# A change to a kernel

A Trainium2 kernel in Tile for eight cores. Each change is traced through the code before it is run; then its result is given, and at the end why.

## The inputs

From the reference program:

~~~python
kernel_name = 'mk_prb_d1_jaxref_r8_314585'
~~~

The reference program's inputs, by name, type and shape, before any split over the cores:

~~~text
L0_attn_x: bfloat16 [4, 1024, 256]
L0_attn_W_kvd: bfloat16 [256, 64]
L0_attn_b_kvd: bfloat16 [64]
L0_attn_W_ku: bfloat16 [64, 2048]
L0_attn_b_ku: bfloat16 [2048]
L0_attn_W_vu: bfloat16 [64, 2048]
L0_attn_b_vu: bfloat16 [2048]
L0_attn_W_kr: bfloat16 [64, 1024]
L0_attn_b_kr: bfloat16 [1024]
L0_attn_W_qd: bfloat16 [256, 192]
L0_attn_b_qd: bfloat16 [192]
L0_attn_W_qu: bfloat16 [192, 2048]
L0_attn_b_qu: bfloat16 [2048]
L0_attn_W_qr: bfloat16 [192, 1024]
L0_attn_b_qr: bfloat16 [1024]
L0_attn_W_o: bfloat16 [2048, 256]
L0_attn_b_o: bfloat16 [256]
L0_ffn_weight: bfloat16 [256, 256]
L0_ffn_bias: bfloat16 [256]
~~~

## The kernel

This version passes the check below.

~~~python
import numpy as np
import concourse.bass as bass
import concourse.tile as tile
from concourse import mybir
F32 = mybir.dt.float32
F16 = mybir.dt.float16
BF = mybir.dt.bfloat16
I32 = mybir.dt.int32
ACT = mybir.ActivationFunctionType
ALU = mybir.AluOpType
AX = mybir.AxisListType
PSUM = bass.MemoryType.PSUM
ALL = [list(range(8))]
def input_shard_spec():
    hb = "hbm"
    return {
        "L0_attn_x": (("core_a", "core_b"), None, None),
        "L0_attn_W_ku": (None, hb),
        "L0_attn_b_ku": (hb,),
        "L0_attn_W_vu": (None, hb),
        "L0_attn_b_vu": (hb,),
        "L0_attn_W_kr": (None, hb),
        "L0_attn_b_kr": (hb,),
        "L0_attn_W_qu": (None, hb),
        "L0_attn_b_qu": (hb,),
        "L0_attn_W_qr": (None, hb),
        "L0_attn_b_qr": (hb,),
        "L0_attn_W_o": (hb, None),
    }
def _tables():
    inv = 1.0 / 10000.0 ** (np.arange(0, 64, 2) / 64.0)
    ang = inv[:, None] * np.arange(1024)[None, :]
    c, s = np.cos(ang), np.sin(ang)
    cos = np.concatenate([c, c, c, c], 0).astype(np.float16)
    sin = np.concatenate([-s, s, -s, s], 0).astype(np.float16)
    return np.stack([cos, sin], 1)
def kernel(tc, ins, outs):
    nc = tc.nc
    g = lambda n: ins["L0_attn_" + n]
    out = outs[0]
    sc = float(1.0 / np.sqrt(192.0))
    ET = mybir.EngineType
    tabs_d = nc.inline_tensor(_tables(), name="ropetab")
    perm_d = nc.inline_tensor(np.eye(128, dtype=np.float16)[np.arange(128) ^ 32], name="perm")
    with (
        tc.tile_pool(name="cst", bufs=1) as cst,
        tc.tile_pool(name="wrk", bufs=2) as wrk,
        tc.tile_pool(name="pp", bufs=3) as pp,
        tc.tile_pool(name="psS", bufs=1, space=PSUM) as psS,
    ):
        S_, A_, V_, G_, T_ = nc.sync, nc.scalar, nc.vector, nc.gpsimd, nc.tensor
        PS = psS.tile([128, 8, 512], F32, name="PS")
        SS = [PS[:, 2 * j:2 * j + 2, :].rearrange("p b k -> p (b k)") for j in range(2)]
        cz = PS[:, 7, :]
        ring = [0]
        def mb():
            ring[0] ^= 1
            return PS[:, 4 + ring[0], :]
        def v3(ap, k, dt=F32):
            return ap.bitcast(dt).rearrange("p (b k) -> p b k", k=k)
        def c4(n=4):
            return v3(cz[:, 0:65 * n], 65)
        xr = g("x")[0].rearrange("(t p) c -> p t c", p=128)
        xt = [cst.tile([128, 4, 256], BF, name=f"xt{h}") for h in range(2)]
        permt = cst.tile([128, 128], F16, name="permt")
        idt = cst.tile([128, 128], F16, name="idt")
        wcat = cst.tile([128, 2, 256], BF, name="wcat")
        wkv = cst.tile([128, 1024], BF, name="wkv")
        wqua = cst.tile([128, 1024], BF, name="wqua")
        wqub = cst.tile([64, 1024], BF, name="wqub")
        browa = cst.tile([10, 128], BF, name="browa")
        browb = cst.tile([16, 128], BF, name="browb")
        wq1 = cst.tile([128, 512], BF, name="wq1")
        wq2 = cst.tile([128, 512], BF, name="wq2")
        wkr = cst.tile([128, 512], BF, name="wkr")
        tabs = cst.tile([128, 2, 1024], F16, name="tabs")
        wo = cst.tile([128, 8, 256], BF, name="wo")
        wf = cst.tile([128, 2, 256], BF, name="wf")
        bo = cst.tile([128, 2, 256], BF, name="bo")
        row = lambda ap, p=128: ap.rearrange("(t p) -> t p", p=p)
        S_.dma_start(xt[0][:, 0:2, :], xr[:, 0:2, :])
        A_.dma_start(xt[0][:, 2:4, :], xr[:, 2:4, :])
        A_.dma_start(permt[:], perm_d[:, :])
        A_.preload_act_table(ACT.Sqrt)
        S_.dma_start(wqua[:], g("W_qu")[0:128, :])
        S_.dma_start(wkv[0:64, :], g("W_ku")[:, :])
        S_.dma_start(wkv[64:128, :], g("W_vu")[:, :])
        S_.dma_start(wcat[:, :, 0:192], g("W_qd").rearrange("(k p) c -> p k c", p=128))
        S_.dma_start(wcat[:, :, 192:256], g("W_kvd").rearrange("(k p) c -> p k c", p=128))
        S_.dma_start(wqub[:], g("W_qu")[128:192, :])
        V_.memset(idt[:].bitcast(F32), 0.0)
        warm = cst.tile([128, 512], F16, name="warm")
        V_.memset(warm[:].bitcast(F32), 0.0)
        for _ in range(8):
            T_.matmul(PS[:, 6, :], warm[:, 0:128], warm[:], start=True, stop=True)
        G_.affine_select(idt[:], idt[:], pattern=[[-1, 128]], compare_op=ALU.not_equal, fill=1.0, base=0,
                         channel_multiplier=1)
        G_.dma_start(browa[0:1, :], row(g("b_qd")[0:128]))
        G_.dma_start(browa[1:2, 0:64], row(g("b_qd")[128:192], 64))
        G_.dma_start(browa[1:2, 64:128], row(g("b_kvd"), 64))
        G_.dma_start(browa[6:10, :], row(g("b_kr")))
        G_.dma_start(browa[2:6, :], row(g("b_qr")))
        G_.dma_start(browb[0:8, :], row(g("b_qu")))
        G_.dma_start(browb[8:16, :], row(g("b_vu")))
        S_.dma_start(xt[1][:], xr[:, 4:8, :])
        S_.dma_start(wkr[64:128, :], g("W_kr")[:, :])
        S_.dma_start(wq1[:], g("W_qr")[0:128, :])
        S_.dma_start(wq2[0:64, :], g("W_qr")[128:192, :])
        S_.dma_start(tabs[:, :, 0:512], tabs_d[:, :, 0:512])
        S_.dma_start(tabs[:, :, 512:1024], tabs_d[:, :, 512:1024])
        id16, perm = idt[:], permt[:]
        idb = cst.tile([128, 128], BF, name="idb")
        cmask = cst.tile([128, 128], BF, name="cmask")
        mhalf = cst.tile([128, 4], F32, name="mhalf")
        a1 = cst.tile([128, 4, 2, 64], F16, name="a1")
        a2 = cst.tile([128, 4, 2, 64], F16, name="a2")
        xnT = [cst.tile([128, 2, 512], F16, name=f"xnT{h}") for h in range(2)]
        m0 = [cst.tile([128, 512], F16, name=f"m0_{h}") for h in range(2)]
        m1 = [cst.tile([128, 512], F16, name=f"m1_{h}") for h in range(2)]
        KQ = [cst.tile([128, 8, 2, 512], F16, name=f"KQ{h}") for h in range(2)]
        Vt = [cst.tile([128, 4, 65], F16, name=f"Vt{h}") for h in range(2)]
        bT = cst.tile([128, 10], F32, name="bT")
        bTh = cst.tile([128, 16], BF, name="bTh")
        bqr = cst.tile([128, 4], F32, name="bqr")
        wkvT = cst.tile([128, 8, 128], BF, name="wkvT")
        wquTa = cst.tile([128, 8, 128], BF, name="wquTa")
        wquTb = cst.tile([128, 8, 64], BF, name="wquTb")
        lb = cst.tile([128, 4], F32, name="lb")
        Mt = cst.tile([128, 4, 256], F16, name="Mt")
        bwT = cst.tile([128, 2, 256], F16, name="bwT")
        bsum = cst.tile([128, 256], F32, name="bsum")
        bias2 = cst.tile([128, 256], F32, name="bias2")
        xb = [cst.tile([128, 4, 256], F32, name=f"xb{h}") for h in range(2)]
        a1v = a1[:].rearrange("p t e k -> p t (e k)")
        a2v = a2[:].rearrange("p t e k -> p t (e k)")
        eps = cst.tile([128, 1], F32, name="eps")
        V_.memset(eps[:], 1e-5)
        V_.memset(mhalf[:], -0.5)
        V_.memset(wq2[64:128, :].bitcast(F32), 0.0)
        V_.memset(wkr[0:64, :].bitcast(F32), 0.0)
        V_.memset(a2[64:128].rearrange("p a b c -> p (a b c)").bitcast(F32), 0.0)
        V_.memset(cmask[:], 0.0)
        for h in range(2):
            V_.memset(Vt[h][:, :, 64:65], 1.0)
        class LN:
            def __init__(s, h):
                s.h = h
            def stats(s, lo, hi):
                if lo == 0:
                    s.st = wrk.tile([128, 4, 6], F32, name="st")
                for t in range(lo, hi):
                    V_.bn_stats(s.st[:, t, :], xt[s.h][:, t, :])
            def rstd(s):
                s.mv = wrk.tile([128, 4, 2], F32, name="mv")
                for t in range(4):
                    V_.bn_aggr(s.mv[:, t, :], s.st[:, t, :])
                ve = wrk.tile([128, 4], F32, name="ve")
                s.rs = wrk.tile([128, 4], F32, name="rs")
                if s.h == 0:
                    A_.activation(ve[:], s.mv[:, :, 1], ACT.Sqrt, bias=eps[:])
                    V_.reciprocal(s.rs[:], ve[:])
                    A_.preload_act_table(ACT.Exp)
                    return
                V_.tensor_scalar_add(ve[:], s.mv[:, :, 1], 1e-5)
                G_.tensor_tensor(s.rs[:], ve[:], mhalf[:], op=ALU.pow)
            def scale(s, eng, lo=0, hi=4):
                if lo == 0:
                    s.xn = wrk.tile([128, 4, 256], F16, name="xn")
                for t in range(lo, hi):
                    eng.tensor_scalar(s.xn[:, t, :], xt[s.h][:, t, :], s.mv[:, t, 0:1], s.rs[:, t:t + 1],
                                     op0=ALU.subtract, op1=ALU.mult)
            def tr(s):
                px = v3(mb(), 512, F16)
                for t in range(4):
                    for k in range(2):
                        T_.transpose(px[:, k, t * 128:(t + 1) * 128], s.xn[:, t, k * 128:(k + 1) * 128], id16)
                V_.tensor_copy(xnT[s.h][:], px)
        def proj(h, m):
            pq = mb()
            for k in range(2):
                T_.matmul(pq, wcat[:, k, m * 128:(m + 1) * 128], xnT[h][:, k, :], start=(k == 0), stop=(k == 1))
            if m == 1:
                if h == 0:
                    V_.tensor_scalar_add(m1[h][:], pq, bT[:, 1:2])
                else:
                    A_.activation(m1[h][:], pq, ACT.Identity, bias=bT[:, 1:2])
                KTv = KQ[h][:, :, 0, :].rearrange("p (t e) s -> p t e s", e=2)
                src = m1[h][64:128, :].unsqueeze(1).broadcast_to([64, 4, 512])
                S_.dma_start(KTv[64:128, :, 0, :], src)
                S_.dma_start(KTv[0:64, :, 1, :], src)
            else:
                A_.activation(m0[h][:], pq, ACT.Identity, bias=bT[:, 0:1])
        def vals(h, b):
            pv = v3(b[:, 0:256], 128, F16)
            for b in range(4):
                T_.transpose(pv[:, b, :], m1[h][:, b * 128:(b + 1) * 128], id16)
            V_.tensor_copy(Vt[h][:, :, 0:64], pv[:, :, 64:128])
        class Prep:
            def __init__(s, h, t):
                s.h, s.t = h, t
                s.cs = slice(t * 128, (t + 1) * 128)
                tb = tabs[:, :, h * 512:(h + 1) * 512].unsqueeze(2).broadcast_to([128, 2, 2, 512])
                s.cos, s.sin = tb[:, 0], tb[:, 1]
            def key(s):
                s.r = wrk.tile([128, 2, 512], F16, name="raw", bufs=4)
                p = mb()
                T_.matmul(p, wkr[:, s.cs], m1[s.h][:], start=True, stop=True)
                A_.activation(s.r[:, 0, :], p, ACT.Identity, bias=bT[:, 6 + s.t:7 + s.t])
            def qry(s, first=False, p=None, swap=True):
                p = mb() if p is None else p
                T_.matmul(p, wq1[:, s.cs], m0[s.h][:], start=True, stop=False)
                T_.matmul(p, wq2[:, s.cs], m1[s.h][:], start=False, stop=True)
                if first:
                    V_.tensor_scalar(s.r[:, 1, :], p, sc, bqr[:, s.t:s.t + 1], op0=ALU.mult, op1=ALU.add)
                else:
                    A_.activation(s.r[:, 1, :], p, ACT.Identity, bias=bqr[:, s.t:s.t + 1], scale=sc)
                s.w = wrk.tile([128, 2, 512], F16, name="sw", bufs=4)
                s.rc = wrk.tile([128, 2, 512], F16, name="rc", bufs=4)
                if not first:
                    G_.tensor_mul(s.rc[:], s.r[:], s.cos)
                if swap and not first:
                    for a, b in ((0, 32), (32, 0), (64, 96), (96, 64)):
                        S_.dma_start(s.w[a:a + 32], s.r[b:b + 32])
            def lat(s, direct, pl=None):
                pl = mb() if pl is None else pl
                T_.matmul(pl, a1v[:, s.t], m0[s.h][:], start=True, stop=False)
                T_.matmul(pl, a2v[:, s.t], m1[s.h][:], start=False, stop=True)
                o, e = KQ[s.h][0:64, 2 * s.t + 1, 1, :], KQ[s.h][64:128, 2 * s.t, 1, :]
                if direct:
                    A_.activation(e, pl[64:128], ACT.Identity, bias=lb[64:128, s.t:s.t + 1], scale=sc)
                    A_.activation(o, pl[0:64], ACT.Identity, bias=lb[0:64, s.t:s.t + 1], scale=sc)
                else:
                    tmp = wrk.tile([128, 512], F16, name="lat")
                    A_.activation(tmp[:], pl, ACT.Identity, bias=lb[:, s.t:s.t + 1], scale=sc)
                    S_.dma_start(o, tmp[0:64])
                    S_.dma_start(e, tmp[64:128])
            def fast(s):
                pw = SS[1].rearrange("p (j k) -> p j k", j=2)
                for j in range(2):
                    T_.matmul(pw[:, j, :], perm, s.r[:, j, :], start=True, stop=True)
                V_.tensor_mul(s.rc[:], s.r[:], s.cos)
                V_.tensor_scalar_mul(lb[:], cz[:, 16:20], sc)
                V_.tensor_mul(s.w[:], pw, s.sin)
            def swap(s, banks):
                for j, p in enumerate(banks):
                    T_.matmul(p, perm, s.r[:, j, :], start=True, stop=True)
                    V_.tensor_mul(s.w[:, j, :], p, s.sin[:, j, :])
            def rope(s, direct, eng, swe=None):
                (swe or eng).tensor_mul(s.w[:], s.w[:], s.sin)
                s.add(direct, eng)
            def add(s, direct, eng):
                e, o = KQ[s.h][0:64, 2 * s.t, :, :], KQ[s.h][64:128, 2 * s.t + 1, :, :]
                if direct:
                    V_.tensor_add(e, s.rc[0:64], s.w[0:64])
                    eng.tensor_add(o, s.rc[64:128], s.w[64:128])
                else:
                    ra = wrk.tile([128, 2, 512], F16, name="ra")
                    eng.tensor_add(ra[:], s.rc[:], s.w[:])
                    S_.dma_start(e, ra[0:64])
                    S_.dma_start(o, ra[64:128])
        def outw(j):
            pm = v3(mb(), 256)
            for h in range(4 * j, 4 * j + 4):
                t, e = h // 2 - 2 * j, h % 2
                T_.matmul(pm[e * 64:(e + 1) * 64, t, :], wkvT[:, h, 64:128], wo[:, h, :], start=True, stop=True)
            A_.copy(Mt[:, 2 * j:2 * j + 2, :], pm)
        def outb():
            pb = mb()[:, 0:256]
            for h in range(8):
                T_.matmul(pb, bTh[:, 8 + h:9 + h].broadcast_to([128, 128]), wo[:, h, :],
                          start=(h == 0), stop=(h == 7))
            V_.scalar_tensor_tensor(bias2[:], pb, 2.0, bsum[:], op0=ALU.mult, op1=ALU.add)
        def resid(h):
            G_.tensor_add(xb[h][:], xt[h][:], bias2[:].unsqueeze(1).broadcast_to([128, 4, 256]))
        bwn = cst.tile([128, 2, 256], F16, name="bwn")
        def ffnw():
            al = cst.tile([128, 2], F32, name="al")
            V_.tensor_reduce(al[:], wf[:], axis=AX.X, op=ALU.add, apply_absolute_value=True)
            V_.tensor_scalar_mul(al[:], al[:], 1.0 / 512.0)
            G_.tensor_scalar(bwn[:], wf[:], 0.0, 2.0, op0=ALU.is_ge, op1=ALU.mult)
            for t in range(2):
                G_.tensor_scalar(bwn[:, t, :], bwn[:, t, :], 1.0, al[:, t:t + 1], op0=ALU.subtract, op1=ALU.mult)
        def ffnt():
            p = v3(mb()[:, 0:256], 256, F16)
            for k in range(2):
                for t in range(2):
                    T_.transpose(p[:, k, t * 128:(t + 1) * 128], bwn[:, t, k * 128:(k + 1) * 128], id16)
            V_.tensor_copy(bwT[:], p)
        every = [cst.tile([128, 8, 256], BF, name=f"ev{i}") for i in range(8)]
        mine = [cst.tile([128, 256], BF, name=f"mi{i}") for i in range(8)]
        cn = [cst.tile([128, 8, 64], F16, name=f"cn{i}") for i in range(8)]
        units = []
        class Unit:
            def __init__(s, *parts):
                s.parts, s.nh, s.n, o = [], 0, 0, 0
                for i, heads in parts:
                    heads = list(heads)
                    nk = 128 * (i + 1)
                    st = 512 if i == 2 else nk
                    s.parts.append((i, heads, o, st, nk, s.nh, s.n))
                    o += st * len(heads)
                    s.nh += len(heads)
                    s.n += (i + 1) * len(heads)
                s.i, s.heads = s.parts[0][0], s.parts[0][1]
            def score(s, i, h, dst, lo, hi):
                hf, ii = i // 4, i % 4
                q = KQ[hf][:, h, 1, ii * 128:(ii + 1) * 128]
                cuts = [lo] + [c for c in (512,) if lo < c < hi] + [hi]
                for a, b in zip(cuts, cuts[1:]):
                    diag = b == 128 * (i + 1)
                    T_.matmul(dst[:, a - lo:b - lo], q, KQ[a // 512][:, h, 0, a % 512:a % 512 + b - a],
                              start=True, stop=not diag)
                    if diag:
                        T_.matmul(dst[:, b - lo - 128:b - lo], idb[:], cmask[:], start=False, stop=True)
            def scores(s):
                s.S = SS[s.b]
                for i, heads, o, st, nk, e0, b0 in s.parts:
                    for h in heads:
                        s.score(i, h, s.S[:, o:o + nk], 0, nk)
                        o += st
            def half(s, j):
                w, b = s.n * 64, s.bk[j]
                j = sorted(s.bk).index(b)
                s.score(s.i, s.heads[0], PS[:, b, 0:w], j * w, j * w + w)
            def whole(s):
                a, b = sorted(s.bk)
                if b == a + 1:
                    return [PS[:, a:b + 1, 0:s.n * 64]]
                return [PS[:, j:j + 1, 0:s.n * 64] for j in (a, b)]
            def rowmax(s):
                s.nm = wrk.tile([128, 8], F32, name="nm", bufs=4)
                if s.bk:
                    w = s.whole()
                    for j, v in enumerate(w):
                        V_.tensor_reduce(s.nm[:, j:j + 1], v, axis=AX.XY, op=ALU.max, negate=True)
                    if len(w) > 1:
                        V_.tensor_tensor(s.nm[:, 0:1], s.nm[:, 0:1], s.nm[:, 1:2], op=ALU.min)
                    return
                for i, heads, o, st, nk, e0, b0 in s.parts:
                    n = len(heads)
                    v = s.S[:, o:o + n * st].rearrange("p (e k) -> p e k", k=st)[:, :, 0:nk]
                    V_.tensor_reduce(s.nm[:, e0:e0 + n], v, axis=AX.X, op=ALU.max, negate=True)
            def exp(s):
                s.P = pp.tile([128, 8, 128], F16, name="P")
                if s.bk:
                    w = s.whole()
                    P = s.P[:, 0:s.n, :].rearrange("p b k -> p (b k)").rearrange("p (v j k) -> p v j k", v=len(w),
                                                                                 k=s.n * 64)
                    for j, v in enumerate(w):
                        A_.activation(P[:, j], v, ACT.Exp, bias=s.nm[:, 0:1])
                    return
                for i, heads, o, st, nk, e0, b0 in s.parts:
                    for e in range(len(heads)):
                        A_.activation(s.P[:, b0:b0 + i + 1, :].rearrange("p b k -> p (b k)"), s.S[:, o:o + nk],
                                      ACT.Exp, bias=s.nm[:, e0 + e:e0 + e + 1])
                        o, b0 = o + st, b0 + i + 1
            def tr(s, split, tiles):
                tiles = [t() for t in tiles]
                m = (s.n + (s is units[-1])) // 2 if split else 5 * s.n // 8
                s.Tp = [(tiles[0], 0, m), (tiles[-1], m, s.n)]
                for Tp, lo, hi in s.Tp:
                    for b in range(lo, hi):
                        T_.transpose(Tp[:, b, :], s.P[:, b, :], id16)
            def copy(s):
                s.PT = pp.tile([128, 8, 128], F16, name="PT")
                for (Tp, lo, hi), f in zip(s.Tp, (V_.tensor_copy, A_.copy)):
                    f(s.PT[:, lo:hi, :], Tp[:, lo:hi, :])
            def pv(s, ctx, c0):
                for i, heads, o, st, nk, e0, b0 in s.parts:
                    for e in range(len(heads)):
                        for b in range(i + 1):
                            T_.matmul(ctx[:, c0, :], s.PT[:, b0 + b, :], Vt[b // 4][:, b % 4, :],
                                      start=(b == 0), stop=(b == i))
                        c0, b0 = c0 + 1, b0 + i + 1
        def norm(ctx, dsts):
            lo, hi = dsts[0][0], dsts[-1][1]
            rl = wrk.tile([128, 4], F32, name="rl", bufs=4)
            V_.reciprocal(rl[:, lo:hi], ctx[:, lo:hi, 64])
            def mul():
                for a, b, dst in dsts:
                    V_.tensor_mul(dst, ctx[:, a:b, 0:64],
                                  rl[:, a:b].unsqueeze(2).broadcast_to([128, b - a, 64]))
            return mul
        class Out:
            def __init__(s, cc, i):
                s.cc, s.i, s.hf, s.ii = cc, i, i // 4, i % 4
            po = cz[:, 256:512]
            def ffn(s):
                for k in range(2):
                    T_.matmul(s.po, xnT[s.hf][:, k, s.ii * 128:(s.ii + 1) * 128], bwT[:, k, :],
                              start=(k == 0), stop=False)
            def tr(s, lo=0, hi=4, tile=None):
                s.pt = tile() if tile else v3(s.po, 128, F16)
                cnf = cn[s.i][:].rearrange("p h k -> p (h k)")
                for t in range(lo, hi):
                    T_.transpose(s.pt[:, t, :], cnf[:, t * 128:(t + 1) * 128], id16)
            def evac(s, lo=0, hi=4, eng=None):
                if lo == 0:
                    s.cT = wrk.tile([128, 4, 128], F16, name="cT")
                (eng or A_.copy)(s.cT[:, lo:hi, :], s.pt[:, lo:hi, :])
            def mm(s, lo=0, hi=4):
                for t in range(lo, hi):
                    T_.matmul(s.po, s.cT[:, t, :], Mt[:, t, :], start=False, stop=(t == 3))
            def send(s):
                i, cc = s.i, s.cc
                V_.scalar_tensor_tensor(mine[i][:], xb[s.hf][:, s.ii, :], 0.5, s.po, op0=ALU.mult, op1=ALU.add)
                cc.remote_dma_broadcast_einops(every[i][:], mine[i][:], remote_sem=cc.sems[i],
                                               repeat="R p f -> S p R f")
            def fin(s, last=False):
                i, cc = s.i, s.cc
                cc.wait_inc(cc.sems[i], 16, acquire=[every[i][:]])
                o = wrk.tile([128, 4, 256], BF, name="o")
                ev = every[i][:].rearrange("p (b e) c -> p b e c", e=2)
                dst = out[:, i * 128:(i + 1) * 128, :].rearrange("b p c -> p b c")
                for eng, q, lo, hi in ((V_, S_, 0, 2), (V_, A_, 2, 4)) if last else ((G_, S_, 0, 4),):
                    eng.tensor_add(o[:, lo:hi], ev[:, lo:hi, 0, :], ev[:, lo:hi, 1, :])
                    q.dma_start(dst[:, lo:hi], o[:, lo:hi])
        def body(cc):
            L0, L1 = LN(0), LN(1)
            V_.tensor_copy(idb[:], id16)
            L0.stats(0, 4)
            L0.rstd()
            G_.affine_select(cmask[:], cmask[:], pattern=[[-1, 128]], compare_op=ALU.is_ge,
                             fill=-1.0e9, base=0, channel_multiplier=1)
            G_.dma_start(wo[:], g("W_o").rearrange("(h d) c -> d h c", d=128))
            G_.dma_start(wf[:], ins["L0_ffn_weight"].rearrange("(t p) c -> p t c", p=128))
            G_.dma_start(bo[:, 0, :], g("b_o")[:].partition_broadcast(128))
            G_.dma_start(bo[:, 1, :], ins["L0_ffn_bias"][:].partition_broadcast(128))
            G_.tensor_add(bsum[:], bo[:, 0, :], bo[:, 1, :])
            def wtr(src, dst, n, b, copy):
                p = PS[:, b, :].bitcast(BF)[:, 0:8 * n].rearrange("p (h k) -> p h k", k=n)
                for h in range(8):
                    T_.transpose(p[:, h, :], src[:, h * 128:(h + 1) * 128], idb[0:n, 0:n])
                copy(dst[:], p)
            def btr(src, n, dst):
                p = cz[:, 0:n // 2].bitcast(BF)
                T_.transpose(p, src[:], idb[0:n, 0:n])
                V_.tensor_copy(dst[:], p)
            L0.scale(V_)
            wtr(wqua, wquTa, 128, 0, A_.copy)
            L0.tr()
            wtr(wkv, wkvT, 128, 2, A_.copy)
            btr(browa, 10, bT)
            btr(browb, 16, bTh)
            V_.tensor_scalar_mul(bqr[:], bT[:, 2:6], sc)
            proj(0, 1)
            proj(0, 0)
            wtr(wqub, wquTb, 64, 3, V_.tensor_copy)
            pr = {(h, t): Prep(h, t) for h in range(2) for t in range(4)}
            q, q2 = pr[0, 0], pr[0, 1]
            L1.stats(0, 2)
            q.key()
            q.qry(first=True)
            pa = SS[0].rearrange("p (j t e k) -> p j t e k", j=2, t=4, e=2)
            pl = cz[:, 16:20]
            for h in range(8):
                T_.matmul(pa[:, 0, h // 2, 1 - h % 2, :], wquTa[:, h, :], wkvT[:, h, 0:64], start=True, stop=True)
            for h in range(8):
                T_.matmul(pa[0:64, 1, h // 2, 1 - h % 2, :], wquTb[:, h, :], wkvT[:, h, 0:64], start=True, stop=True)
            for h in range(8):
                e = 1 - h % 2
                T_.matmul(pl[e * 64:(e + 1) * 64, h // 2:h // 2 + 1], wkvT[:, h, 0:64], bTh[:, h:h + 1],
                          start=True, stop=True)
            A_.copy(a1[:], pa[:, 0])
            A_.copy(a2[0:64], pa[0:64, 1])
            q.fast()
            q.lat(True)
            q2.key()
            q2.qry(p=cz, swap=False)
            q2.lat(False, PS[:, 6, :])
            q.add(True, V_)
            for t in range(4):
                hs = [2 * t, 2 * t + 1]
                units[len(units):] = [Unit((3, hs)), Unit((2, hs)), Unit((1, hs), (0, hs))]
            n1 = len(units)
            K0 = n1 + 2
            order = (5, 6, 7, 4)
            for i, hs in ((5, (0, 1, 2, 3)), (6, (0, 1, 2, 3)), (5, (4, 5, 6, 7)), (6, (4, 5, 6, 7)),
                          (7, range(8)), (4, range(8))):
                units[len(units):] = [Unit((i, [h])) for h in hs]
            N = len(units)
            for k in range(N):
                units[k].b, j = k % 2, 2 * (k - K0)
                units[k].bk = (j % 5, (j + 1) % 5) if k >= K0 + 2 else None
            done = {i: max(k for k in range(N) if units[k].i == i) for i in order}
            nop = lambda: (lambda: None)
            xy, zz, pe, md = [], {}, {}, {}
            K = lambda h, t: (lambda: pr[h, t].key())
            Q = lambda h, t: (lambda: pr[h, t].qry())
            L = lambda h, t: (lambda: pr[h, t].lat(False))
            R = lambda h, t, d, e: (lambda: pr[h, t].rope(d, e))
            P = lambda h, t: [K(h, t), Q(h, t), L(h, t)]
            early = {0: [L(0, 2), K(0, 3)], 1: [Q(0, 3), L(0, 3)]}
            xy += [lambda: outw(0), lambda: outw(1), lambda: proj(1, 1), lambda: proj(1, 0), K(1, 0), Q(1, 0), L(1, 0)]
            xy += [lambda: vals(1, mb())] + P(1, 1) + P(1, 2) + P(1, 3) + [outb, ffnt]
            zz = {0: [lambda: pr[0, 1].add(True, V_), lambda: vals(0, cz)],
                  2: [R(0, 2, False, V_), L1.tr], 3: [ffnw],
                   11: [R(1, 2, False, G_)], 12: [R(1, 3, False, G_)],
                  10: [lambda: resid(0)], 18: [lambda: resid(1)]}
            yy = {8: [R(1, 0, False, V_)], 9: [R(1, 1, False, V_)],3: [lambda: pr[0, 3].rope(False, G_, V_)]}
            outs_ = {i: Out(cc, i) for i in range(8)}
            def at(n, f):
                zz.setdefault(n, []).append(f)
            for j, i in enumerate((3, 2, 1, 5, 6, 0, 7)):
                o, e = outs_[i], n1 + 1 + 4 * j
                at(e, o.tr)
                at(e, o.evac)
                at(e + 1, o.ffn)
                at(e + 1, o.mm)
                md[e + 2] = o.send
                at(e + 4, lambda o=o: o.fin())
            o = outs_[order[-1]]
            TB = [lambda b=b: v3(PS[:, b, :], 128, F16) for b in range(8)]
            x, y = units[N - 2].bk
            fb, = set(range(5)) - set(units[N - 2].bk) - set(units[N - 1].bk)
            def part():
                o.po = PS[:, fb, 256:512]
                o.ffn()
                o.mm(0, 2)
            at(N - 3, lambda: o.tr(0, 2, TB[fb]))
            at(N - 3, lambda: o.evac(0, 2))
            at(N - 2, part)
            def finish(k):
                u = units[k]
                if k < n1:
                    ctx = c4()
                    u.pv(ctx, 0)
                    return lambda: norm(ctx, [(e0, e0 + len(hs), cn[i][:, hs[0]:hs[0] + len(hs), :])
                                              for i, hs, o, st, nk, e0, b0 in u.parts])
                h, ctx = u.heads[0], c4()
                if k == N - 1:
                    ctx = v3(PS[:, 6, 0:260], 65)
                u.pv(ctx, h % 4)
                lo, hi = {N - 3: (0, 2), N - 2: (2, 3), N - 1: (3, 4)}.get(k, (0, 4 if h % 4 == 3 else 0))
                if hi:
                    return lambda: norm(ctx, [(lo, hi, cn[u.i][:, h // 4 * 4 + lo:h // 4 * 4 + hi, :])])
                return lambda: (lambda: None)
            pr[0, 2].key()
            units[0].scores()
            L1.stats(2, 4)
            units[0].rowmax()
            pr[0, 2].qry()
            units[1].scores()
            units[1].rowmax()
            q2.swap([PS[:, 6, :], cz])
            units[0].exp()
            for k in range(K0):
                units[k + 1].exp()
                for f in early.get(k, []):
                    f()
                units[k].tr(False, TB[6:7])
                units[k + 2].scores()
                units[k].copy()
                for f in yy.get(k, []):
                    f()
                units[k + 2].rowmax()
                if k == 0:
                    L1.rstd()
                    L1.scale(G_)
                if xy and k > 1:
                    xy.pop(0)()
                (finish(k - 1) if k else nop)()()
                if xy and k > 1:
                    xy.pop(0)()
                for f in zz.get(k, []):
                    f()
            assert not xy
            units[K0 + 2].half(0)
            for k in range(K0, N - 1):
                units[k + 1].exp()
                if k in md:
                    md[k]()
                if k + 2 < N:
                    units[k + 2].half(1)
                    units[k + 2].rowmax()
                if k + 3 < N:
                    units[k + 3].half(0)
                units[k].tr(True, TB[5:7])
                nrm = finish(k - 1)
                units[k].copy()
                nrm()()
                for f in zz.get(k, []):
                    f()
            units[N - 1].tr(True, [TB[x], TB[5]])
            units[N - 1].copy()
            o.tr(2, 3, TB[y])
            o.evac(2, 3)
            finish(N - 2)()()
            finish(N - 1)()()
            o.tr(3, 4, TB[y])
            o.evac(3, 4, V_.tensor_copy)
            o.mm(2, 4)
            o.send()
            o.fin(True)
        with tc.collective(replica_groups=ALL, shared_outs=[e[:] for e in every], sems=8) as cc:
            with tc.manual_schedule(engines={ET.PE, ET.Activation, ET.DVE, ET.Pool}):
                body(cc)
~~~

## The check

Each version is built for the chip and then run in the instruction-level simulator with its race detector on. The run must end, and the outputs must be finite and agree with the reference within bounds. A version can fail by a data race, a semaphore race, a deadlock, NaN or inf, wrong values, a read of memory that it has not written, or a refusal by the build. The simulator fills memory that was never written with NaN and refuses most reads of bytes that still belong to an earlier tile. Tile gives a tile its slot at its first write; tiles of one tag take their slots in the order in which the code first writes them, while other ready work may be reordered; a deadlock over slots is found when the kernel is built.

## Change 1, to the kernel above

~~~diff
--- before.py
+++ after.py
@@ -264,11 +264,19 @@
                 t, e = h // 2 - 2 * j, h % 2
                 T_.matmul(pm[e * 64:(e + 1) * 64, t, :], wkvT[:, h, 64:128], wo[:, h, :], start=True, stop=True)
             A_.copy(Mt[:, 2 * j:2 * j + 2, :], pm)
+        ob = cst.tile([128, 2], F16, name="ob")
         def outb():
+            pb = mb()[:, 0:2]
+            for c in range(2):
+                for h in range(8):
+                    T_.matmul(pb[:, c:c + 1], wo[:, h, c * 128:(c + 1) * 128], bTh[:, 8 + h:9 + h],
+                              start=(h == 0), stop=(h == 7))
+            V_.tensor_copy(ob[:], pb)
+        def outb2():
             pb = mb()[:, 0:256]
-            for h in range(8):
-                T_.matmul(pb, bTh[:, 8 + h:9 + h].broadcast_to([128, 128]), wo[:, h, :],
-                          start=(h == 0), stop=(h == 7))
+            for c in range(2):
+                T_.matmul(pb[:, c * 128:(c + 1) * 128], ob[:, c:c + 1].broadcast_to([128, 128]), id16,
+                          start=True, stop=True)
             V_.scalar_tensor_tensor(bias2[:], pb, 2.0, bsum[:], op0=ALU.mult, op1=ALU.add)
         def resid(h):
             G_.tensor_add(xb[h][:], xt[h][:], bias2[:].unsqueeze(1).broadcast_to([128, 4, 256]))
@@ -492,7 +500,7 @@
             P = lambda h, t: [K(h, t), Q(h, t), L(h, t)]
             early = {0: [L(0, 2), K(0, 3)], 1: [Q(0, 3), L(0, 3)]}
             xy += [lambda: outw(0), lambda: outw(1), lambda: proj(1, 1), lambda: proj(1, 0), K(1, 0), Q(1, 0), L(1, 0)]
-            xy += [lambda: vals(1, mb())] + P(1, 1) + P(1, 2) + P(1, 3) + [outb, ffnt]
+            xy += [lambda: vals(1, mb())] + P(1, 1) + P(1, 2) + P(1, 3) + [outb, lambda: (outb2(), ffnt())]
             zz = {0: [lambda: pr[0, 1].add(True, V_), lambda: vals(0, cz)],
                   2: [R(0, 2, False, V_), L1.tr], 3: [ffnw],
                    11: [R(1, 2, False, G_)], 12: [R(1, 3, False, G_)],
@@ -548,7 +556,7 @@
                 units[k + 1].exp()
                 for f in early.get(k, []):
                     f()
-                units[k].tr(False, TB[6:7])
+                units[k].tr(k > 11, TB[5:7] if k > 11 else TB[6:7])
                 units[k + 2].scores()
                 units[k].copy()
                 for f in yy.get(k, []):
~~~

### Trace

1. The diff, in order.
 - A new tile `ob`, [128, 2] F16, is added in pool `cst`.
 - `outb` now takes `mb()[:, 0:2]`, runs 16 one-column matmuls with `wo` stationary and `bTh` moving, and copies the result to `ob`.
 - A new `outb2` takes a second `mb()`, runs two matmuls of broadcast `ob` columns against `id16`, and writes `bias2`.
 - In `xy`, the last entry `ffnt` becomes `lambda: (outb2(), ffnt())`; `outb` stays next to last.
 - In the K0 loop, `units[k].tr` uses banks 5 and 6 with `split` true for k > 11.

2. The new matmuls in `outb`. The stationary operand `wo[:, h, c*128:(c+1)*128]` is BF [128, 128], and the moving operand `bTh[:, 8+h:9+h]` is BF [128, 1]. The output `pb[:, c:c+1]` is F32 [128, 1], so the shapes agree. Does the second group's `start` damage the first? The Trainium skill's PSUM page says that a first matmul clears bits over the bank and not data. Group c=0 has ended at h=7 before c=1 starts at h=0, so column 0 keeps its sum.
 The copy to `ob` is F32 PSUM to F16 SBUF on the Vector engine, which is legal; the narrower-write rule concerns only outputs in PSUM.

3. `outb2` algebra. The stationary `ob[:, c:c+1].broadcast_to([128, 128])` gives out[m, n] = sum over p of ob[p, c] * I[p, n] = ob[n, c]. Columns c*128 + n therefore hold the output bias for that column, the same on every partition. The old form computed the same row directly. Both operands are F16, `id16` is complete from the start of the body, and 256 F32 columns fit one bank. The arithmetic matches up to F16 rounding of a small bias.

4. The order of `mb()`. One extra call lies between `outb` and `ffnt`, so `ffnt` takes the other bank of 4 and 5. Does a later user depend on the parity? The later `mb()` users are none: `xy` ends there, and `L1.tr` runs at k = 2. Bank 4 is next used by `SS`? `SS` covers banks 0 to 3, and the later `bk` pairs cover 0 to 4. All of these are views of the one tile `PS`, so accesses to the same bank are tracked and ordered. Nothing fails there.

5. The transposes at k > 11. n1 = 12 and K0 = 14, so only k = 12 and k = 13 change. Those units are `Unit((5, [0]))` and `Unit((5, [1]))`, with n = 6. With `split` true, m = (6 + 0) // 2 = 3, and the old formula gives 5*6 // 8 = 3. Blocks 0 to 2 go to bank 5 and blocks 3 to 5 to bank 6. `TB[5:7]` yields two callables, each a view of eight 128-wide F16 blocks, and `copy` walks the same two ranges. The last `mb()` call falls before k = 12 if `xy` is empty by then, which the next step counts.

6. Count of `xy`. The first line holds 7 entries, indices 0 to 6. The second has `vals` at 7, `P(1,1)` at 8 to 10, `P(1,2)` at 11 to 13, `P(1,3)` at 14 to 16, `outb` at 17, and the combined lambda at 18. There are 19 entries.
 The loop pops twice per trip, guarded by `if xy and k > 1`. Trip k=2 takes 0 and 1, k=6 takes 8 and 9, k=9 takes 14 and 15, k=10 takes 16 and 17, and k=11 takes 18 at its first pop. So `xy` is empty from k = 11 on, `assert not xy` holds, and banks 4 and 5 have no `mb()` user at k = 12. Step 5 closes.

7. Who reads `bias2`, and when? The reader is `resid`: `G_.tensor_add(xb[h][:], xt[h][:], bias2[:]...)`. The table has `10: [lambda: resid(0)], 18: [lambda: resid(1)]`. In the loop `for f in zz.get(k, []): f()` comes after both pops of the same trip.
 Previously trip 10 ran `outb` as its second pop, which wrote `bias2`, and then `resid(0)`. After the change trip 10 runs the new `outb`, which writes only `ob`, and then `resid(0)`. The write of `bias2` moves to trip 11, in `outb2`.

8. Could another line write `bias2` earlier? It is allocated as `cst.tile([128, 256], F32, name="bias2")`. The memsets cover `eps`, `mhalf`, parts of `wq2`, `wkr` and `a2`, `cmask`, and the ones column of `Vt`; none touches `bias2`. The only writer is the `scalar_tensor_tensor` now in `outb2`.
 Could the scheduler put the write first? The body runs in `manual_schedule` with Pool and DVE listed, and dependencies follow code order: the read in `resid(0)` precedes the write, so the pair is ordered read then write. The later write waits for the read rather than the reverse.

9. Consequence. The Pool add at trip 10 consumes [128, 256] F32 bytes that nothing has written, in a tile whose slot would come only at its first write. `xb[0]` then feeds `send` for outputs 0 to 3, so NaN would follow downstream, but the read itself comes first. `resid(1)` at k = 18 is after trip 11 and sees the proper value.

10. Weighing. The matmul algebra, bank use and transposes hold. The certain fault, on every schedule, is the read of `bias2` by `resid(0)` one trip before its sole writer. It is met as an unwritten read, ahead of any NaN in an output. The forecast is failure by a read of never-written memory.

Verdict before the run: it reads memory that it has not written, or goes out of bounds (chance of passing: 3 in 100).

### Result

The version read memory that it had not written, or went out of bounds.

~~~text
concourse.bass_interp.WorkerFailure: Worker process crashed during simulation: 1 (exit code 1), 2 (exit code 1), 3 (exit code 1), 4 (exit code 1), 5 (exit code 1), 6 (exit code 1), 7 (exit code 1), 8 (exit code 1)
Worker 1 raised RuntimeError: Attempt to read data for sbuf tensor bias2_186 (id: 49) accessed memory that's uninitialized
(The other workers' errors are in this exception's `raised`, and on stderr.)
~~~

## Trying a fix

Steps 7 to 9 found this fault. The sbuf tensor `bias2_186` (id 49) of the message is `bias2`: `resid(0)` in trip 10 reads it, and `outb2` writes it in trip 11. All workers, 1 to 8, stop there.

~~~diff
--- before.py
+++ after.py
@@ -504,6 +504,6 @@
             zz = {0: [lambda: pr[0, 1].add(True, V_), lambda: vals(0, cz)],
                   2: [R(0, 2, False, V_), L1.tr], 3: [ffnw],
-                   11: [R(1, 2, False, G_)], 12: [R(1, 3, False, G_)],
-                  10: [lambda: resid(0)], 18: [lambda: resid(1)]}
+                   11: [R(1, 2, False, G_), lambda: resid(0)], 12: [R(1, 3, False, G_)],
+                  18: [lambda: resid(1)]}
             yy = {8: [R(1, 0, False, V_)], 9: [R(1, 1, False, V_)],3: [lambda: pr[0, 3].rope(False, G_, V_)]}
             outs_ = {i: Out(cc, i) for i in range(8)}
~~~

Trip 11 pops `outb2` before it runs its `zz` entries, so `resid(0)` now follows the write of `bias2`. The first reader of `xb[0]` is the `send` of output 3 at `md[15]`, four trips later. No tile or semaphore count changes. What remains is a hidden fault in the one-column matmuls or in the transposes through banks 5 and 6; both resemble forms already used in the kernel, so this weighs little. Chance of passing: 93 in 100.

The patched version passed the check.

The pass confirms the moved read and the untested rest of the change together, not each alone; the patched version was not run on a chip. The patch cures the fault: `resid(0)` reads the real bias. It gives up one trip of slack before the `send` at `md[15]`. List 12 would also do by the code. The first try's "All workers, 1 to 8, stop there" overstates: only worker 1's error is printed.

## Why change 1 failed

The rule is in the check's text: a version fails by "a read of memory that it has not written". Before the change the old `outb`, at index 17 of `xy`, wrote the bias at the second pop of trip 10, just ahead of the `zz` entries of that trip.

By the code a chip (not run) would also be harmed. The add would use leftover SBUF bytes, and `xb[0]` goes into `mine` for outputs 0 to 3.

The trace in hindsight. The forecast was right. Steps 6 and 7 decided it, and the count holds on recount: 7 + 12 = 19 entries.

Step 8's list, "The memsets cover `eps`, `mhalf`, parts of `wq2`, `wkr` and `a2`, `cmask`, and the ones column of `Vt`", is incomplete: `idt` and `warm` are memset too. The conclusion that none touches `bias2` stands.

The failing run does not by itself test steps 2 to 5. The patched version keeps that algebra and those transposes and passed, and the pass showed no second fault.

To carry over. When a function in a popped work list is split in two and the write of a shared tile moves to the later half, recount the trip of that write against every reader scheduled by a fixed trip number, such as `resid(0)` here.
